# Multi-head attention block followed by a routed two-choice mixture-of-experts layer

A Trainium2 kernel in raw Bass, and a series of changes to it. Each change is traced through the code, then its result is given.

The kernel runs eight batches of 512 tokens through attention in a software pipeline of four head groups per batch with eight slots each. In a second phase eight experts process the dispatched rows. TensorE writes transposes and matmuls into PSUM banks. Banks 6 and 7 are shared by the uses listed in `SHARED`, which the Scalar and Vector engines copy out, while Pool splits operands, normalises and issues the indirect DMAs, and SP issues most of the plain loads and stores. The engines run independent instruction streams, and each hand-over is ordered by a counting semaphore such as `full[name]`, `done[name]`, `y_full` or `y_bias`. In the expert phase most buffers come in pairs indexed by `r`, the parity of the expert, and a last loop adds the two expert rows of each token to the attention output.

## The inputs

The reference program's inputs, by name, type and shape:

~~~text
L0_attn_x: float32 [8, 512, 128]
L0_attn_w_att_val: float32 [16, 8, 8]
L0_attn_wv_w: float32 [128, 128]
L0_attn_wv_b: float32 [128]
L0_attn_out_w: float32 [128, 128]
L0_attn_out_b: float32 [128]
L0_ffn_rw1: float32 [128, 512]
L0_ffn_rb1: float32 [512]
L0_ffn_rw2: float32 [512, 8]
L0_ffn_rb2: float32 [8]
L0_ffn_ew1: float32 [8, 128, 512]
L0_ffn_eb1: float32 [8, 512]
L0_ffn_ew2: float32 [8, 512, 128]
L0_ffn_eb2: float32 [8, 128]
~~~

## The kernel

This version passes the check below. Parts that the changes do not touch are left out, as marked.

~~~python
from contextlib import ExitStack
import concourse.bass as bass
from concourse import mybir
F32 = mybir.dt.float32
BF16 = mybir.dt.bfloat16
I32 = mybir.dt.int32
U32 = mybir.dt.uint32
ALU = mybir.AluOpType
ACT = mybir.ActivationFunctionType
AXIS = mybir.AxisListType
P = 128
NB, T, C = 8, 512, 128
NH, D = 16, 8
TT = T // P
HG = 4
GB = NH // HG
NG = NB * GB
STACK = 64
PARTS = 6
MROW = PARTS * D
NE, CAP, HID = 8, 512, 512
HC = HID // P
NTOK = NB * T
REC = C + 2
SCALE = float(D) ** -0.5
EPS = 1e-5
DROPPED = float(1 << 20)
SLOTS = 8
UNITS = HG * TT
BANK_PLAIN, BANK_ACC, BANK_SHARED = 3, 5, 6
SHARED = [
    (0, 0, "kT", 2, 0, 0), (0, 2, "qT", 2, 0, 0), (0, 3, "avT", -1, 0, 0), (0, 4, "oT", -1, 1, 0),
    (0, 5, "out", -1, 1, 0), (0, 6, "mT", 1, 0, 0), (0, 7, "zT", 1, 1, 0),
    (1, 0, "kT", 2, 0, 0), (1, 1, "qv", 1, 2, 0), (1, 2, "qT", 2, 0, 0), (1, 3, "avT", -1, 0, 0),
    (1, 4, "qv", 1, 2, 1), (1, 4, "yT", -1, 1, 0), (1, 5, "hid", -1, 4, 0), (1, 6, "mT", 1, 0, 0),
    (1, 7, "hid", -1, 4, 1),
    (2, 0, "kT", 2, 0, 0), (2, 0, "hid", -1, 4, 2), (2, 1, "hid", -1, 4, 3), (2, 2, "qT", 2, 0, 0),
    (2, 3, "avT", -1, 0, 0), (2, 4, "logT", -1, 1, 0), (2, 5, "logit", -1, 1, 0), (2, 6, "mT", 1, 0, 0),
    (3, 0, "kT", 2, 0, 0), (3, 2, "qT", 2, 0, 0), (3, 3, "avT", -1, 0, 0), (3, 4, "rank", -1, 1, 0),
    (3, 6, "mT", 1, 0, 0),
]
USES = ("kT", "qT", "mT", "avT", "oT", "zT", "qv", "out", "yT", "hid", "logT", "logit", "rank")
def live(i, n):
    return not isinstance(i, int) or 0 <= i < n
def need(eng, sem, count):
    if not isinstance(count, int) or count > 0:
        eng.wait_ge(sem, count)
def use_index(b, use):
    g, _, _, off, per, _ = use
    return b + off if per else GB * b + g + off
def use_exists(b, use):
    return live(use_index(b, use), NB if use[4] else NG)
def use_count(b, use):
    i = use_index(b, use)
    return i * use[4] + use[5] + 1 if use[4] else i + 1
def use_before(b, k):
    for back in range(4):
        for n in reversed(range(k if back == 0 else len(SHARED))):
            if use_exists(b - back, SHARED[n]) and use_bank(b - back, n) == use_bank(b, k):
                return SHARED[n][2], use_count(b - back, SHARED[n])
    return None
def use_bank(b, k):
    name, o = SHARED[k][2], SHARED[k][5]
    if isinstance(b, int) and (b, name) == (NB, "hid"):
        return o
    return BANK_SHARED + k % 2
def bank_named(name):
    return use_bank(0, [use[2] for use in SHARED].index(name))
def score_bank(n):
    return 1 if n == GB * UNITS - 1 else n % 3
def scores_before(b, n):
    m = n - 1
    while score_bank(m % (GB * UNITS)) != score_bank(n):
        m -= 1
    return GB * UNITS * b + m + 1
def half(i):
    return i // 2
def run_batches(eng, body):
    body(-1)
    body(0)
    body(1)
    with eng.Fori(2, NB - 2) as b:
        body(b)
    body(NB - 2)
    body(NB - 1)
    body(NB)
def build(nc, x, w_att, wv_w, wv_b, out_w, out_b, rw1, rb1, rw2, rb2, ew1, eb1, ew2, eb2, out):
    rec_d = nc.dram_tensor("dispatched_rows", (NE * CAP, REC), F32).ap()
    y_d = nc.dram_tensor("expert_rows", (2 * NTOK, C), F32).ap()
# ... lines 90 to 93 left out
    with ExitStack() as ctx:
        def sb(name, shape, dt=F32):
            return ctx.enter_context(nc.sbuf_tensor(name, shape, dt))
        def sem(name):
            return ctx.enter_context(nc.semaphore(name))
# ... lines 99 to 163 left out
        slot_f = sb("slot_f", [P, 2, TT, 1])
        slot = sb("slot", [P, 2, TT, 1], I32)
        dest = sb("dest", [P, TT, 2])
        blank = sb("blank", [P, 1, TT, REC])
        rec_l = [sb(f"rec_l{i}", [P, TT, REC]) for i in range(2)]
        w1 = [sb(f"w1_{i}", [P, HID]) for i in range(2)]
        w2 = [sb(f"w2_{i}", [P, HC, C]) for i in range(2)]
        b2 = [sb(f"b2_{i}", [P, 1, C]) for i in range(2)]
        meta = [sb(f"meta{i}", [P, TT, 2]) for i in range(2)]
        yb = [sb(f"yb{i}", [P, TT, C]) for i in range(2)]
        xT = [sb(f"xT{i}", [P, CAP]) for i in range(2)]
        hT = [sb(f"hT{i}", [P, HC, CAP]) for i in range(2)]
        y = [sb(f"y{i}", [P, TT, C]) for i in range(2)]
        f_y = [probs[:, i, 0:2, :].rearrange("p k (t c) -> p k t c", t=TT) for i in range(2)]
        f_s = [probs[:, i, 2, :].rearrange("p (t c) -> p t c", t=TT) for i in range(2)]
        f_o = [probs[:, i, 3, :].rearrange("p (t c) -> p t c", t=TT) for i in range(2)]
        ps = ctx.enter_context(nc.psum_tensor("ps", [P, 8, 512], F32))
        plain = [ps[:, BANK_PLAIN + i, :] for i in range(2)]
        acc = ps[:, BANK_ACC, :]
        att_in, raw_in, loaded = sem("att_in"), sem("raw_in"), sem("loaded")
        xa_in, xb_in, x2_out = sem("xa_in"), sem("xb_in"), sem("x2_out")
        blank_out, rec_out = sem("blank_out"), sem("rec_out")
        pool_c, dve_c, act_c, pe_c = sem("pool_c"), sem("dve_c"), sem("act_c"), sem("pe_c")
        pool_waits, dve_waits = sem("pool_waits"), sem("dve_waits")
        kT_done_2 = sem("kT_done_2")
        full = {n: sem(f"{n}_full") for n in USES}
        done = {n: sem(f"{n}_done") for n in USES}
# ... lines 191 to 202 left out
        def two(name):
            return [sem(f"{name}{r}") for r in range(2)]
# ... lines 205 to 212 left out
        def _(sp):
# ... lines 214 to 216 left out
            sp.dma_start(w_raw[:, 1, :], out_w).then_inc(raw_in, 16)
            sp.dma_start(b_raw[0:NE * HC, :], eb1.rearrange("e (c p) -> (e c) p", p=P)).then_inc(raw_in, 16)
            sp.dma_start(b_raw[NE * HC:NE * HC + HC, :], rb1.rearrange("(c p) -> c p", p=P)).then_inc(raw_in, 16)
            sp.wait_ge(pool_c, 1)
            sp.dma_start(rw2_s[:, :, 0:NE], rw2.rearrange("(c p) e -> p c e", p=P)).then_inc(loaded, 16)
            def weights_2(e, r):
                sp.dma_start(w2[r][:, :, :], ew2[e].rearrange("(c p) n -> p c n", p=P)).then_inc(w_in[r], 16)
                sp.dma_start(b2[r][:, :, :], eb2[bass.ds(e, 1), :].rearrange("(a b) c -> a b c", a=1)
                             .broadcast_to([P, 1, C])).then_inc(w_in[r], 16)
            def prepare():
                sp.dma_start(rec_d.rearrange("(p e n) r -> p e n r", p=P, n=TT),
                             blank[:, :, :, :].broadcast_to([P, NE, TT, REC])).then_inc(blank_out, 16)
                for k in range(2):
                    for b in range(NB):
                        sp.dma_start(y_v[k, b], blank[:, 0, :, 0:C]).then_inc(blank_out, 16)
                for r in range(2):
                    sp.dma_start(w1[r][:, :], ew1[r]).then_inc(w_in[r], 16)
                    weights_2(r, r)
            def batch(b):
# ... lines 236 to 239 left out
                if live(f, NB):
                    need(sp, z_done, f)
                    sp.dma_start(x_a[:, :, :], x_in[f]).then_inc(xa_in, 16)
                if isinstance(b, int) and b == 0:
                    prepare()
                if live(k, NB):
                    sp.wait_ge(done["out"], k + 1)
                    sp.dma_start(x2_all[:, bass.ds(k, 1), :, :], x2[:, :, :]).then_inc(x2_out, 16)
            run_batches(sp, batch)
            def rows(e, r):
                need(sp, xT_full, e - 1)
                need(sp, meta_done, e - 1)
                sp.dma_start(rec_l[r][:, :, :], rec_v[e]).then_inc(rl_in[r], 16)
            def expert(e, r):
                rows(e, r)
                need(sp, h_full, HC * (e - 1))
                sp.dma_start(w1[r][:, :], ew1[e]).then_inc(w_in[r], 16)
                need(sp, y_bias, e - 1)
                weights_2(e, r)
            sp.wait_ge(rec_out, 16 * 2 * TT * NB)
            rows(0, 0)
            rows(1, 1)
            with sp.Fori(1, NE // 2) as i:
                expert(2 * i, 0)
                expert(2 * i + 1, 1)
            def finish(c, r):
                need(sp, f_sum, c - 1)
                sp.dma_start(f_y[r][:, 0, :, :], y_v[0, c]).then_inc(f_in[r], 16)
                sp.dma_start(f_y[r][:, 1, :, :], y_v[1, c]).then_inc(f_in[r], 16)
            for r in range(2):
                sp.wait_ge(y_out[r], 16 * TT * NE // 2)
            finish(0, 0)
            finish(1, 1)
# ... lines 273 to 278 left out
        def _(pe):
# ... lines 280 to 283 left out
            pe.transpose(ps[:, 0, 2 * P:2 * P + NE * HC + HC], b_raw[:, :],
                         ident[0:NE * HC + HC, 0:NE * HC + HC]).then_inc(pe_c, 1)
            pe.wait_ge(act_c, 1)
            pe.wait_ge(pool_c, 2)
            pe.wait_ge(loaded, 16 * 5)
            pe.wait_ge(dve_c, 2)
            def scores(b, G, g, j):
                st, pair = j // 2, j % 2
                if j == 0:
                    need(pe, done["mT"], G + 1)
                for i in range(2):
                    n = UNITS * g + 2 * j + i
                    need(pe, exp_done, scores_before(b, n))
                    pe.matmul(ps[:, score_bank(n), :], ks[g][:, 2 * pair + i, st * P:(st + 1) * P],
                              qm[g % 2][:, pair, :], start=True, stop=True).then_inc(score_full, 1)
            def values(G, g, st):
                if st == 0:
                    need(pe, av_out, G)
                    need(pe, v_done, G + 1)
                need(pe, exp_done, UNITS * G + HG * (st + 1))
                for h in range(HG):
                    mm = pe.matmul(acc[32 * h:32 * h + 32, :], va[g][:, st, h, :], probs[:, st, h, :],
                                   start=(st == 0), stop=(st == TT - 1))
                mm.then_inc(av_part, 1)
            def plain_scores(X, gx, u):
                tt, h = u // HG, u % HG
                if u == 0:
                    need(pe, done["kT"], X + 1)
                    need(pe, kT_done_2, X + 1)
                    need(pe, done["qT"], X + 1)
                need(pe, max_done, TT * HG * X + u - 1)
                pe.matmul(plain[u % 2], qs[gx % 2][:, h // 2, tt * P:(tt + 1) * P],
                          ks[gx % 4][:, h, :], start=True, stop=True).then_inc(plain_full, 1)
            def stack_transposes(shared, src):
                for pair in range(2):
                    for tt in range(TT):
                        n = pair * TT + tt
                        mm = pe.transpose(shared.bitcast(BF16)[:, n * P:(n + 1) * P],
                                          src[:, tt, 2 * pair:2 * pair + 2, :].rearrange("p h c -> p (h c)"),
                                          identb[:, :])
                return mm
            def token_transposes(shared, tile):
                for tt in range(TT):
                    mm = pe.transpose(shared[:, tt * P:(tt + 1) * P], tile(tt), ident[:, :])
                return mm
            def shared_use(b, k):
# ... lines 330 to 383 left out
                elif name == "rank":
                    need(pe, mask_done, i + 1)
                    for n, w in enumerate((before, onesb)):
                        for tt in range(TT):
                            mm = pe.matmul(shared[:, n * NE:(n + 1) * NE], w[:, :], mask[:, tt, :],
                                           start=(tt == 0), stop=(tt == TT - 1))
                mm.then_inc(full[name], 1)
            def batch(b):
                for g in range(GB):
                    G = GB * b + g
# ... lines 394 to 410 left out
                            for k in uses:
                                shared_use(b, k)
            run_batches(pe, batch)
            def rows_T(e, r):
                pe.wait_ge(rl_in[r], 16 * (half(e) + 1))
                need(pe, xT_done, e - 1)
                for n in range(TT):
                    mm = pe.transpose(ps[:, r, n * P:(n + 1) * P], rec_l[r][:, n, 0:C], ident[:, :])
                mm.then_inc(xT_full, 1)
            def first(e, r, chunks):
                pe.wait_ge(w_in[r], 48 * (half(e) + 1))
                pe.wait_ge(xT_done, e + 1)
                for c in chunks:
                    need(pe, h_act if c < 2 else h_dve, 2 * (e - 1) + c % 2 + 1)
                    pe.matmul(ps[:, 2 + c, :], w1[r][:, c * P:(c + 1) * P], xT[r][:, :],
                              start=True, stop=True).then_inc(h_full, 1)
            def second(e, r):
                pe.wait_ge(h_act, 2 * (e + 1))
                pe.wait_ge(h_dve, 2 * (e + 1))
                need(pe, y_bias, e - 1)
                for n in range(TT):
                    for c in range(HC):
                        mm = pe.matmul(ps[:, 6 + r, n * C:(n + 1) * C], hT[r][:, c, n * P:(n + 1) * P],
                                       w2[r][:, c, :], start=(c == 0), stop=(c == HC - 1))
                mm.then_inc(y_full, 1)
            def expert(e, r, last=False):
                first(e, r, (0, 1))
                second(e - 1, 1 - r)
                first(e, r, (2, 3))
                if not last:
                    rows_T(e + 1, 1 - r)
            pe.wait_ge(exp_done, UNITS * NG)
            pe.wait_ge(max_done, TT * HG * NG)
            pe.wait_ge(av_out, NG)
            pe.wait_ge(done["rank"], NB)
            rows_T(0, 0)
            first(0, 0, range(HC))
            rows_T(1, 1)
            expert(1, 1)
            with pe.Fori(1, NE // 2 - 1) as i:
                expert(2 * i, 0)
                expert(2 * i + 1, 1)
            expert(NE - 2, 0)
            expert(NE - 1, 1, last=True)
            second(NE - 1, 1)
        @block.scalar
        def _(act):
            def load(dst, src):
                act.dma_start(dst, src).then_inc(loaded, 16)
            load(bv_row[:, :], wv_b.rearrange("(a c) -> a c", a=1).broadcast_to([P, C]))
            load(bo_row[:, :], out_b.rearrange("(a c) -> a c", a=1).broadcast_to([P, C]))
            load(rw1_s[:, :], rw1)
            load(rb2_row[:, :], rb2.rearrange("(a c) -> a c", a=1).broadcast_to([P, NE]))
            act.wait_ge(pool_c, 1)
            act.activation(identb[:, :], ident[:, :], ACT.Copy)
            act.wait_ge(pe_c, 1)
            act.activation(w_qv[:, 1, :], ps[:, 0, 0:P], ACT.Copy)
            act.activation(w_out[:, :], ps[:, 0, P:2 * P], ACT.Copy)
            act.activation(b_hid[:, :], ps[:, 0, 2 * P:2 * P + NE * HC + HC], ACT.Copy).then_inc(act_c, 1)
            act.wait_ge(act_c, 1)
            act.wait_ge(dve_c, 2)
            def exps(G, g, j):
                st, pair = j // 2, j % 2
                need(act, av_part, TT * (G - 1) + st + 1)
                for i in range(2):
                    act.wait_ge(score_full, UNITS * G + 2 * j + i + 1)
                    act.activation(probs[:, st, 2 * pair + i, :], ps[:, score_bank(UNITS * g + 2 * j + i), :],
                                   ACT.Exp, scale=SCALE).then_inc(exp_done, 1)
            def read_out(b, k):
                use = SHARED[k]
                g, _, name, off, _, o = use
                i = use_index(b, use)
                dst, func, bias = None, ACT.Copy, 0.0
                src = ps[:, use_bank(b, k), :]
                if name == "kT":
                    dst = ks[(g + off) % 4][0:STACK, 0:HG:2, :]
                    src = src.bitcast(BF16)[0:STACK, :].rearrange("p (a t) -> p a t", a=2)
                    need(act, score_full, UNITS * (i - 3))
                elif name == "qT":
                    dst, src = qs[(g + off) % 2][:, :, :].rearrange("p a t -> p (a t)"), src.bitcast(BF16)
                    need(act, plain_full, TT * HG * (i - 1))
                elif name == "mT":
                    dst, src = qm[(g + off) % 2][:, :, :].rearrange("p a t -> p (a t)"), src.bitcast(BF16)
                    need(act, score_full, UNITS * (i - 1))
                elif name == "oT":
                    dst = oT[:, :]
                    need(act, full["out"], i)
                elif name == "zT":
                    dst = zT[:, :]
                    need(act, full["qv"], 2 * i)
                elif name == "yT":
                    dst = yT[:, :]
                    need(act, full["hid"], HC * i)
                elif name == "qv":
                    dst = qv[:, 2 * o:2 * o + 2, :, :].rearrange("p t a c -> p (t a c)")
                    need(act, split_done, GB * i)
                    need(act, v_done, GB * i)
                elif name == "hid":
                    dst, func, bias = hid[:, o, :], ACT.Relu, b_hid[:, NE * HC + o:NE * HC + o + 1]
                    need(act, full["logT"], i)
                elif name == "logT":
                    dst = logT[:, :]
                    need(act, full["logit"], i)
                else:
                    return
                act.wait_ge(full[name], use_count(b, use))
                act.activation(dst, src, func, bias=bias).then_inc(done[name], 1)
            def batch(b):
                for g in range(GB):
                    G = GB * b + g
                    for j in range(SLOTS):
                        if live(G, NG):
                            exps(G, g, j)
                        if j == 1 and live(G - 1, NG):
                            act.wait_ge(av_part, TT * G)
                            need(act, full["avT"], G - 1)
                            act.activation(av[:, :], acc, ACT.Copy).then_inc(av_out, 1)
                        for k, use in enumerate(SHARED):
                            if use[0:2] == (g, j) and use_exists(b, use):
                                read_out(b, k)
                        if (g, j) == (3, 2) and live(b - 1, NB):
                            act.wait_ge(gap_done, b)
                            act.activation(e_gap[:, :], gap[:, :], ACT.Exp).then_inc(egap_done, 1)
            run_batches(act, batch)
            def expert(e, r):
                act.wait_ge(xT_full, e + 1)
                act.activation(xT[r][:, :], ps[:, r, :], ACT.Copy).then_inc(xT_done, 1)
                need(act, y_full, e - 1)
                for c in range(2):
                    act.wait_ge(h_full, HC * e + c + 1)
                    act.activation(hT[r][:, c, :], ps[:, 2 + c, :], ACT.Relu,
                                   bias=b_hid[:, bass.ds(HC * e + c, 1)]).then_inc(h_act, 1)
            expert(0, 0)
            expert(1, 1)
            with act.Fori(1, NE // 2) as i:
                expert(2 * i, 0)
                expert(2 * i + 1, 1)
            def store(c, r):
                act.wait_ge(f_done, c + 1)
                act.dma_start(out_v[c], f_o[r][:, :, :]).then_inc(done_out[r], 16)
            with act.Fori(0, NB // 2) as i:
                store(2 * i, 0)
                store(2 * i + 1, 1)
        @block.vector
        def _(v):
# ... lines 556 to 561 left out
            def fill_keys_and_values():
                for i in range(4):
                    v.memset(ks[i][:, :, :], 0.0)
                    v.memset(va[i][:, :, :, D + 1:32], 0.0)
                    ins = v.memset(va[i][:, :, :, D:D + 1], 1.0)
                ins.then_inc(dve_c, 1)
            def statistics(part, src, stat, mv, q, i, ready):
                if part < 2:
                    for tt in (2 * part, 2 * part + 1):
                        v.bn_stats(stat[:, tt, :], src[:, tt, :]).then_inc(q, 1)
                    return
                for tt in range(TT):
                    v.wait_ge(q, TT * i + tt + 1)
                    if not isinstance(i, int):
                        v.sem_inc(dve_waits, 1)
                    a = v.bn_aggr(mv[:, tt, :], stat[:, tt, :])
                a.then_inc(ready, 1)
            def read_out(b, k):
                use = SHARED[k]
                g, _, name, off, _, _ = use
                i = use_index(b, use)
                shared = ps[:, use_bank(b, k), :]
                shared_b = shared.bitcast(BF16)
                if name == "kT":
                    need(v, score_full, UNITS * (i - 3))
                    v.wait_ge(full["kT"], i + 1)
                    v.tensor_copy(ks[(g + off) % 4][STACK:P, 1:HG:2, :],
                                  shared_b[STACK:P, :].rearrange("p (a t) -> p a t", a=2)).then_inc(kT_done_2, 1)
                elif name == "avT":
                    t4 = shared.rearrange("p (t h c) -> p t h c", t=TT, h=HG)
                    v.wait_ge(full["avT"], i + 1)
                    v.reciprocal(inv_sum[:, :, :, :], t4[:, :, :, D:D + 1]).then_inc(inv_q, 1)
                    v.wait_ge(inv_q, i + 1)
                    if (g + off) % GB == 0:
                        need(v, full["oT"], b + (g + off) // GB)
                    h0 = HG * ((g + off) % GB)
                    v.tensor_tensor(o_tok[:, :, h0:h0 + HG, :], t4[:, :, :, 0:D],
                                    inv_sum[:, :, :, :].broadcast_to([P, TT, HG, D]), ALU.mult)\
                     .then_inc(done["avT"], 1)
                elif name == "out":
                    v.wait_ge(xbo_done, i + 1)
                    need(v, x2_out, 16 * i)
                    need(v, y_norm, i)
                    v.wait_ge(full["out"], i + 1)
                    v.tensor_tensor(x2[:, :, :].rearrange("p t c -> p (t c)"), shared,
                                    x_bo[:, :, :].rearrange("p t c -> p (t c)"), ALU.add)\
                     .then_inc(done["out"], 1)
            CHAIN = 24
            def route(i, h):
                n = CHAIN * i + (0, 0, 0, 1, 2, 3, 4, 5, 6, 7, 8, 9, 10, 11, 11, 12, 13, 15, 17, 19, 21, 23)[h]
                def step(ins):
                    nonlocal n
                    n += 1
                    ins.then_inc(route_q, 1)
                def last():
                    v.wait_ge(route_q, n)
                def largest(k):
                    step(v.tensor_reduce(top[:, k, :, :], logits[:, :, :], AXIS.X, ALU.max))
                def at_largest(k):
                    step(v.tensor_tensor(tmp[:, :, :], logits[:, :, :], top[:, k, :, :].broadcast_to([P, TT, NE]),
                                         ALU.is_equal))
                def numbered(k):
                    step(v.tensor_tensor(tmp[:, :, :], tmp[:, :, :], falling[:, :, :].broadcast_to([P, TT, NE]),
                                         ALU.mult))
                def first_place(k):
                    step(v.tensor_reduce(pick[:, k, :, :], tmp[:, :, :], AXIS.X, ALU.max))
                def one_hot(k):
                    step(v.tensor_tensor(chosen[:, k, :, :], falling[:, :, :].broadcast_to([P, TT, NE]),
                                         pick[:, k, :, :].broadcast_to([P, TT, NE]), ALU.is_equal))
                if h == 1:
                    v.wait_ge(pool_c, 3)
                    v.wait_ge(full["logit"], i + 1)
                    need(v, egap_done, i)
                    v.tensor_tensor(logits[:, :, :],
                                    ps[:, bank_named("logit"), 0:TT * NE].rearrange("p (t e) -> p t e", t=TT),
                                    rb2_row[:, :].rearrange("p (a e) -> p a e", a=1).broadcast_to([P, TT, NE]),
                                    ALU.add).then_inc(done["logit"], 1)
                elif h == 2:
                    v.wait_ge(done["logit"], i + 1)
                    largest(0)
                elif h in (3, 9):
# ... lines 643 to 674 left out
                elif h == 16:
# ... lines 676 to 678 left out
                    step(v.tensor_tensor(rec[:, :, 1, C], e_gap[:, :], den[:, :], ALU.mult))
                    v.wait_ge(full["rank"], i + 1)
                    v.tensor_tensor(pos[:, 0, :], ps[:, bank_named("rank"), 0:NE], taken[:, :], ALU.add)
                    v.tensor_tensor(taken[:, :], ps[:, bank_named("rank"), NE:2 * NE], taken[:, :], ALU.add)\
                     .then_inc(done["rank"], 1)
                elif h == 17:
                    v.wait_ge(done["rank"], i + 1)
                    step(v.tensor_tensor(pos[:, 1, :], pos[:, 0, :], mask[:, 0, :], ALU.add))
                    last()
# ... lines 688 to 703 left out
                elif h == 21:
                    last()
                    step(v.tensor_reduce(slot_f[:, :, :, :], slot_e[:, :, :, :], AXIS.X, ALU.add))
                    last()
                    v.tensor_copy(slot[:, :, :, :], slot_f[:, :, :, :]).then_inc(route_done, 1)
            def maximum(X, gx, u):
                if u == 0:
                    need(v, m_done, X - 1)
                v.wait_ge(plain_full, TT * HG * X + u + 1)
                v.tensor_reduce(neg_max[gx % 2][:, u // HG, u % HG, :], plain[u % 2], AXIS.X,
                                ALU.max, negate=True).then_inc(max_done, 1)
            def side_work(b, g, h):
                if g == 1 and live(b + 2, NB) and 4 <= h < 7:
                    if h == 4:
                        v.wait_ge(xa_in, 16 * (b + 3))
                        v.wait_ge(z_done, b + 2)
                    statistics(h - 4, x_a, stat_a, mv_a, st_q, b + 2, stat_a_done)
                if g == 0 and live(b - 1, NB) and 12 <= h < 15:
                    if h == 12:
                        v.wait_ge(done["out"], b)
                    statistics(h - 12, x2, stat_b, mv_b, st2_q, b - 1, stat_b_done)
                if (g, h) >= (2, 11) and live(b - 1, NB):
                    route(b - 1, h - 10 if g == 2 else h + 6)
            def batch(b):
                for g in range(GB):
                    G = GB * b + g
                    for j in range(SLOTS):
                        X, gx = (G + 1, g + 1) if j < 4 else (G + 2, g + 2)
                        if live(X, NG):
                            maximum(X, gx, (2 * j + 8) % 16)
                        uses = [k for k, use in enumerate(SHARED) if use[0:2] == (g, j) and use_exists(b, use)]
                        if j % 2 == 0:
                            for k in uses:
# ... lines 737 to 742 left out
                            for k in uses:
                                read_out(b, k)
            v.wait_ge(xa_in, 16)
            for part in range(3):
                statistics(part, x_a, stat_a, mv_a, st_q, 0, stat_a_done)
            fill_keys_and_values()
            v.wait_ge(dve_c, 2)
            v.wait_ge(loaded, 16 * 5)
            run_batches(v, batch)
            def expert(e, r):
                need(v, y_full, e - 1)
                for c in range(2, HC):
                    v.wait_ge(h_full, HC * e + c + 1)
                    v.tensor_scalar(hT[r][:, c, :], ps[:, 2 + c, :], b_hid[:, bass.ds(HC * e + c, 1)], 0.0,
                                    ALU.add, ALU.max).then_inc(h_dve, 1)
            def weigh(e, r):
                need(v, y_out[r], 16 * TT * (half(e)))
                v.wait_ge(meta_done, e + 1)
                v.wait_ge(y_full, e + 1)
                v.tensor_tensor(yb[r][:, :, :], ps[:, 6 + r, :].rearrange("p (t c) -> p t c", t=TT),
                                b2[r][:, :, :].broadcast_to([P, TT, C]), ALU.add).then_inc(y_bias, 1)
                v.wait_ge(y_bias, e + 1)
                for n in range(TT):
                    v.tensor_tensor(y[r][:, n, :], yb[r][:, n, :],
                                    meta[r][:, n, 0:1].broadcast_to([P, C]), ALU.mult).then_inc(y_done, 1)
            expert(0, 0)
            weigh(0, 0)
            expert(1, 1)
            with v.Fori(1, NE // 2) as i:
                for r in range(2):
                    weigh(2 * i + r - 1, 1 - r)
                    expert(2 * i + r, r)
            weigh(NE - 1, 1)
            v.wait_ge(x2_out, 16 * NB)
            def finish(c, r):
                v.wait_ge(f_in[r], 32 * (half(c) + 1))
                v.tensor_tensor(f_s[r][:, :, :], f_y[r][:, 0, :, :], f_y[r][:, 1, :, :], ALU.add).then_inc(f_sum, 1)
                v.wait_ge(f_sum, c + 1)
                need(v, done_out[r], 16 * half(c))
                v.tensor_tensor(f_o[r][:, :, :], x2_all[:, bass.ds(c, 1), :, :].rearrange("p a t c -> p (a t) c"),
                                f_s[r][:, :, :], ALU.add).then_inc(f_done, 1)
            finish(0, 0)
            finish(1, 1)
# ... lines 786 to 789 left out
        def _(pool):
            q = 0
            def quiet(ins):
                nonlocal q
                q += 1
                ins.then_inc(set_q, 1)
                pool.wait_ge(set_q, q)
# ... lines 797 to 813 left out
            def router_constants():
# ... lines 815 to 825 left out
                pool.iota(dest[:, :, :], pattern=[[1, TT], [NTOK, 2]], base=0, channel_multiplier=TT,
                          allow_small_or_imprecise_dtypes=True).then_inc(pool_c, 1)
                pool.wait_ge(pool_c, 3)
            SET = q + 6
            def hold(semaphore, count):
                need(pool, semaphore, count)
                if not isinstance(count, int):
                    pool.sem_inc(pool_waits, 1)
            def split(X, gx, batches):
# ... lines 835 to 839 left out
                for n, (src, dst, first, second, ready) in enumerate((
# ... lines 841 to 851 left out
                    st = stage[:, n, :, :, :]
                    pool.tensor_scalar(st, s, 1.0, 0.0, ALU.mult, ALU.add).then_inc(split_q, 1)
                    hold(split_q, base + 3 * n + 1)
                    st3 = st.rearrange("p t h (a d) -> p (t h) a d", a=1)
# ... lines 856 to 863 left out
            def values(X, gx):
                i = gx % GB
                need(pool, dve_c, 2)
                need(pool, loaded, 16 * 5)
                hold(av_part, TT * (X - 3))
                for tt in range(TT):
                    ins = pool.tensor_tensor(
                        va[i][:, tt, :, 0:D],
                        qv[:, tt, 1, :].rearrange("p (h d) -> p h d", d=D)[:, HG * i:HG * i + HG, :],
                        bv_row[:, :].rearrange("p (h d) -> p h d", d=D)[:, HG * i:HG * i + HG, :], ALU.add)
                ins.then_inc(v_done, 1)
            def maxima(X, gx):
                i = gx % GB
                m = neg_max[gx % 2]
                hold(full["qT"], X + 1)
                hold(max_done, TT * HG * (X + 1))
                pool.tensor_scalar(qa[i][:, :, :, MROW:MROW + 1], m[:, :, :, :], 1.0, 0.0, ALU.mult, ALU.add)\
                    .then_inc(split_m, 1)
                hold(split_m, SET + X + 1)
                pool.tensor_tensor(qa[i][:, :, :, MROW + 1:MROW + 2], m[:, :, :, :],
                                   qa[i][:, :, :, MROW:MROW + 1], ALU.subtract).then_inc(m_done, 1)
            def normalise(mv, ln, sem_q, i, out_of, src, ready):
                pool.tensor_scalar(ln[:, 0, :], mv[:, :, 1], 1.0, EPS, ALU.mult, ALU.add).then_inc(sem_q, 1)
                pool.tensor_scalar(ln[:, 2, :], mv[:, :, 0], -1.0, 0.0, ALU.mult, ALU.add).then_inc(sem_q, 1)
                hold(sem_q, 3 * i + 2)
                pool.tensor_tensor(ln[:, 1, :], ln[:, 0, :], neg_half[:, :], ALU.pow).then_inc(sem_q, 1)
                hold(sem_q, 3 * i + 3)
                for tt in range(TT):
                    ins = pool.tensor_scalar(out_of(tt), src(tt), ln[:, 2, tt:tt + 1], ln[:, 1, tt:tt + 1],
                                             ALU.add, ALU.mult)
                ins.then_inc(ready, 1)
            def dispatch(k, tiles):
                hold(route_done, k + 1)
                hold(blank_out, 16 * (1 + 2 * NB))
                for tt in tiles:
                    for c in range(2):
                        pool.indirect_dma_start(
                            out=rec_d, out_offset=bass.IndirectOffsetOnAxis(
                                ap=slot[:, c, tt, :].bitcast(U32), axis=0),
                            in_=rec[:, tt, c, :], in_offset=None, bounds_check=NE * CAP - 1,
                            oob_is_err=False).then_inc(rec_out, 16)
            def batch(b):
                for g in range(GB):
                    G = GB * b + g
                    def next_split(X, gx):
                        if live(X, NG):
                            hold(z_done, b + gx // GB + 1)
                            split(X, gx, b + gx // GB + 1)
                    def next_maxima():
                        if live(G + 1, NG):
                            maxima(G + 1, g + 1)
# ... lines 915 to 931 left out
                    elif g == 1:
                        if live(b - 1, NB):
# ... lines 934 to 939 left out
                            pool.tensor_scalar(rec[:, :, :, C + 1].bitcast(I32), dest[:, :, :], 1.0, 0.0,
                                               ALU.mult, ALU.add).then_inc(dest_q, 1)
                            hold(dest_q, 2 * k + 1)
                            pool.tensor_scalar(dest[:, :, :], dest[:, :, :], 1.0, float(T), ALU.mult, ALU.add)\
# ... lines 944 to 954 left out
                    if live(G + 3, NG):
                        values(G + 3, g + 3)
                    if g == 2 and live(b, NB):
                        hold(xb_in, 16 * (b + 1))
                        hold(done["out"], b)
                        pool.tensor_tensor(x_bo[:, :, :], x_b[:, :, :],
                                           bo_row[:, :].rearrange("p (a c) -> p a c", a=1).broadcast_to([P, TT, C]),
                                           ALU.add).then_inc(xbo_done, 1)
            run_batches(pool, batch)
            dispatch(NB - 1, range(TT))
            def scatter(e, r):
                for n in range(TT):
                    hold(y_done, TT * e + n + 1)
                    pool.indirect_dma_start(
                        out=y_d, out_offset=bass.IndirectOffsetOnAxis(
                            ap=meta[r][:, n, 1:2].bitcast(U32), axis=0),
                        in_=y[r][:, n, :], in_offset=None, bounds_check=2 * NTOK - 1,
                        oob_is_err=False).then_inc(y_out[r], 16)
            def routing_of(e, r):
                hold(rl_in[r], 16 * (half(e) + 1))
                hold(y_out[r], 16 * TT * half(e))
                pool.tensor_copy(meta[r][:, :, :].bitcast(I32), rec_l[r][:, :, C:C + 2].bitcast(I32))\
                    .then_inc(meta_done, 1)
                hold(meta_done, e + 1)
            routing_of(0, 0)
            routing_of(1, 1)
            scatter(0, 0)
            scatter(1, 1)
# ... lines 983 to 986 left out
_INS = ['L0_attn_x', 'L0_attn_w_att_val', 'L0_attn_wv_w', 'L0_attn_wv_b', 'L0_attn_out_w', 'L0_attn_out_b',
        'L0_ffn_rw1', 'L0_ffn_rb1', 'L0_ffn_rw2', 'L0_ffn_rb2', 'L0_ffn_ew1', 'L0_ffn_eb1', 'L0_ffn_ew2',
        'L0_ffn_eb2']
_OUTS = [((NB, T, C), 'float32')]
def kernel(**inputs):
# ... lines 992 to 997 left out
    for name in _INS:
        a = _np.ascontiguousarray(inputs[name])
        arrays[f"in_{name}_dram"] = a
        args.append(nc.dram_tensor(f"in_{name}_dram", a.shape, _mybir.dt.from_np(a.dtype), kind="ExternalInput").ap())
    for i, (shape, dtype) in enumerate(_OUTS):
        dt = _mybir.dt.from_np(_np.dtype(dtype))
        args.append(nc.dram_tensor(f"out_{i}_dram", shape, dt, kind="ExternalOutput").ap())
# ... lines 1005 to 1009 left out
~~~

## The check

Each version is built for the chip and then run in the instruction-level simulator with its race detector on. The run must end, and the outputs must be finite and agree with the reference within bounds. A version can fail by a data race (a PSUM bank conflict among them), a semaphore race, a deadlock, NaN or inf, wrong values, a read of memory that it has not written, or a refusal by the build. The simulator fills memory that was never written with NaN and refuses most reads of bytes that still belong to an earlier tile.

## Change 1, to the kernel above

~~~diff
--- before.py
+++ after.py
@@ -27,6 +27,7 @@
 DROPPED = float(1 << 20)
 SLOTS = 8
 UNITS = HG * TT
+BUSY = (0,)
 BANK_PLAIN, BANK_ACC, BANK_SHARED = 3, 5, 6
 SHARED = [
     (0, 0, "kT", 2, 0, 0), (0, 2, "qT", 2, 0, 0), (0, 3, "avT", -1, 0, 0), (0, 4, "oT", -1, 1, 0),
@@ -170,7 +171,7 @@
         w2 = [sb(f"w2_{i}", [P, HC, C]) for i in range(2)]
         b2 = [sb(f"b2_{i}", [P, 1, C]) for i in range(2)]
         meta = [sb(f"meta{i}", [P, TT, 2]) for i in range(2)]
-        yb = [sb(f"yb{i}", [P, TT, C]) for i in range(2)]
+        yb = sb("yb", [P, TT, C])
         xT = [sb(f"xT{i}", [P, CAP]) for i in range(2)]
         hT = [sb(f"hT{i}", [P, HC, CAP]) for i in range(2)]
         y = [sb(f"y{i}", [P, TT, C]) for i in range(2)]
@@ -417,10 +418,10 @@
                 for n in range(TT):
                     mm = pe.transpose(ps[:, r, n * P:(n + 1) * P], rec_l[r][:, n, 0:C], ident[:, :])
                 mm.then_inc(xT_full, 1)
-            def first(e, r, chunks):
+            def first(e, r):
                 pe.wait_ge(w_in[r], 48 * (half(e) + 1))
                 pe.wait_ge(xT_done, e + 1)
-                for c in chunks:
+                for c in range(HC):
                     need(pe, h_act if c < 2 else h_dve, 2 * (e - 1) + c % 2 + 1)
                     pe.matmul(ps[:, 2 + c, :], w1[r][:, c * P:(c + 1) * P], xT[r][:, :],
                               start=True, stop=True).then_inc(h_full, 1)
@@ -444,14 +445,15 @@
             pe.wait_ge(av_out, NG)
             pe.wait_ge(done["rank"], NB)
             rows_T(0, 0)
-            first(0, 0, range(HC))
+            first(0, 0)
             rows_T(1, 1)
-            expert(1, 1)
-            with pe.Fori(1, NE // 2 - 1) as i:
-                expert(2 * i, 0)
-                expert(2 * i + 1, 1)
-            expert(NE - 2, 0)
-            expert(NE - 1, 1, last=True)
+            second(0, 0)
+            first(1, 1)
+            with pe.Fori(1, NE // 2) as i:
+                for r in range(2):
+                    rows_T(2 * i + r, r)
+                    second(2 * i + r - 1, 1 - r)
+                    first(2 * i + r, r)
             second(NE - 1, 1)
         @block.scalar
         def _(act):
@@ -486,12 +488,14 @@
                     dst = ks[(g + off) % 4][0:STACK, 0:HG:2, :]
                     src = src.bitcast(BF16)[0:STACK, :].rearrange("p (a t) -> p a t", a=2)
                     need(act, score_full, UNITS * (i - 3))
+                    if g in BUSY:
+                        act.wait_ge(full[name], i + 1)
+                        act.activation(ks[(g + off) % 4][STACK:P, 1:HG:2, :],
+                                       ps[STACK:P, use_bank(b, k), :].bitcast(BF16)
+                                       .rearrange("p (a t) -> p a t", a=2), ACT.Copy).then_inc(kT_done_2, 1)
                 elif name == "qT":
                     dst, src = qs[(g + off) % 2][:, :, :].rearrange("p a t -> p (a t)"), src.bitcast(BF16)
                     need(act, plain_full, TT * HG * (i - 1))
-                elif name == "mT":
-                    dst, src = qm[(g + off) % 2][:, :, :].rearrange("p a t -> p (a t)"), src.bitcast(BF16)
-                    need(act, score_full, UNITS * (i - 1))
                 elif name == "oT":
                     dst = oT[:, :]
                     need(act, full["out"], i)
@@ -582,11 +586,16 @@
                 i = use_index(b, use)
                 shared = ps[:, use_bank(b, k), :]
                 shared_b = shared.bitcast(BF16)
-                if name == "kT":
+                if name == "kT" and g not in BUSY:
                     need(v, score_full, UNITS * (i - 3))
                     v.wait_ge(full["kT"], i + 1)
                     v.tensor_copy(ks[(g + off) % 4][STACK:P, 1:HG:2, :],
                                   shared_b[STACK:P, :].rearrange("p (a t) -> p a t", a=2)).then_inc(kT_done_2, 1)
+                elif name == "mT":
+                    need(v, score_full, UNITS * (i - 1))
+                    v.wait_ge(full["mT"], i + 1)
+                    v.tensor_copy(qm[(g + off) % 2][:, :, :].rearrange("p a t -> p (a t)"), shared_b)\
+                     .then_inc(done["mT"], 1)
                 elif name == "avT":
                     t4 = shared.rearrange("p (t h c) -> p t h c", t=TT, h=HG)
                     v.wait_ge(full["avT"], i + 1)
@@ -756,15 +765,15 @@
                     v.tensor_scalar(hT[r][:, c, :], ps[:, 2 + c, :], b_hid[:, bass.ds(HC * e + c, 1)], 0.0,
                                     ALU.add, ALU.max).then_inc(h_dve, 1)
             def weigh(e, r):
+                v.wait_ge(y_full, e + 1)
+                need(v, y_done, e)
+                v.tensor_tensor(yb[:, :, :], ps[:, 6 + r, :].rearrange("p (t c) -> p t c", t=TT),
+                                b2[r][:, :, :].broadcast_to([P, TT, C]), ALU.add).then_inc(y_bias, 1)
                 need(v, y_out[r], 16 * TT * (half(e)))
+                v.wait_ge(y_bias, e + 1)
                 v.wait_ge(meta_done, e + 1)
-                v.wait_ge(y_full, e + 1)
-                v.tensor_tensor(yb[r][:, :, :], ps[:, 6 + r, :].rearrange("p (t c) -> p t c", t=TT),
-                                b2[r][:, :, :].broadcast_to([P, TT, C]), ALU.add).then_inc(y_bias, 1)
-                v.wait_ge(y_bias, e + 1)
-                for n in range(TT):
-                    v.tensor_tensor(y[r][:, n, :], yb[r][:, n, :],
-                                    meta[r][:, n, 0:1].broadcast_to([P, C]), ALU.mult).then_inc(y_done, 1)
+                v.tensor_tensor(y[r][:, :, :], yb[:, :, :], meta[r][:, :, 0:1].broadcast_to([P, TT, C]),
+                                ALU.mult).then_inc(y_done, 1)
             expert(0, 0)
             weigh(0, 0)
             expert(1, 1)
@@ -963,8 +972,8 @@
             run_batches(pool, batch)
             dispatch(NB - 1, range(TT))
             def scatter(e, r):
+                hold(y_done, e + 1)
                 for n in range(TT):
-                    hold(y_done, TT * e + n + 1)
                     pool.indirect_dma_start(
                         out=y_d, out_offset=bass.IndirectOffsetOnAxis(
                             ap=meta[r][:, n, 1:2].bitcast(U32), axis=0),
~~~

The change moves the `mT` copy to the Vector engine and group 0's second `kT` copy to the Scalar engine, keeps one `yb`, reorders TensorE's expert loop and counts `y_done` once per expert. Two things are to be checked: whether `kT_done_2`, raised from two engines, reaches each count only after the copies it stands for, and whether `yb` is rewritten only after its multiply has finished.

Group 0's `kT` use has index `i = 4*b + 2` and Scalar raises `kT_done_2` there. `if name == "kT" and g not in BUSY:` leaves groups 1 to 3 to Vector, so each use adds one. At slot 4 of group G Vector runs `maximum` with `X = G + 2`, `u = 0`, and that matmul waited `need(pe, kT_done_2, X + 1)`. Vector therefore enters group G + 1 with the count at least G + 3. Before Scalar's use i, `exps` waits for scores of group i - 2, and those wait for `done["mT"]` at i - 1. Vector alone raises it, at slot 6 of group i - 3, past the slot 4 where the count had reached i. Each increment thus lands on a count that already covers all earlier uses.

In `weigh`, the one multiply per expert raises `y_done` by 1, and the experts run in order. `need(v, y_done, e)` before the add means multiplies 0 to e - 1 have finished reading `yb`. The multiply itself waits for `y_bias` at e + 1, and Pool's `scatter` for `y_done` at e + 1.

Verdict: it passes the check.

Result: the version passed the check.

## Change 2, to the kernel above

~~~diff
--- before.py
+++ after.py
@@ -254,7 +254,7 @@
                 rows(e, r)
                 need(sp, h_full, HC * (e - 1))
                 sp.dma_start(w1[r][:, :], ew1[e]).then_inc(w_in[r], 16)
-                need(sp, y_bias, e - 1)
+                need(sp, y_bias, TT * (e - 1))
                 weights_2(e, r)
             sp.wait_ge(rec_out, 16 * 2 * TT * NB)
             rows(0, 0)
@@ -427,12 +427,12 @@
             def second(e, r):
                 pe.wait_ge(h_act, 2 * (e + 1))
                 pe.wait_ge(h_dve, 2 * (e + 1))
-                need(pe, y_bias, e - 1)
+                need(pe, y_bias, TT * (e - 1))
                 for n in range(TT):
                     for c in range(HC):
                         mm = pe.matmul(ps[:, 6 + r, n * C:(n + 1) * C], hT[r][:, c, n * P:(n + 1) * P],
                                        w2[r][:, c, :], start=(c == 0), stop=(c == HC - 1))
-                mm.then_inc(y_full, 1)
+                    mm.then_inc(y_full, 1)
             def expert(e, r, last=False):
                 first(e, r, (0, 1))
                 second(e - 1, 1 - r)
@@ -535,7 +535,7 @@
             def expert(e, r):
                 act.wait_ge(xT_full, e + 1)
                 act.activation(xT[r][:, :], ps[:, r, :], ACT.Copy).then_inc(xT_done, 1)
-                need(act, y_full, e - 1)
+                need(act, y_full, TT * (e - 1))
                 for c in range(2):
                     act.wait_ge(h_full, HC * e + c + 1)
                     act.activation(hT[r][:, c, :], ps[:, 2 + c, :], ACT.Relu,
@@ -750,7 +750,7 @@
             v.wait_ge(loaded, 16 * 5)
             run_batches(v, batch)
             def expert(e, r):
-                need(v, y_full, e - 1)
+                need(v, y_full, TT * (e - 1))
                 for c in range(2, HC):
                     v.wait_ge(h_full, HC * e + c + 1)
                     v.tensor_scalar(hT[r][:, c, :], ps[:, 2 + c, :], b_hid[:, bass.ds(HC * e + c, 1)], 0.0,
@@ -758,11 +758,12 @@
             def weigh(e, r):
                 need(v, y_out[r], 16 * TT * (half(e)))
                 v.wait_ge(meta_done, e + 1)
-                v.wait_ge(y_full, e + 1)
-                v.tensor_tensor(yb[r][:, :, :], ps[:, 6 + r, :].rearrange("p (t c) -> p t c", t=TT),
-                                b2[r][:, :, :].broadcast_to([P, TT, C]), ALU.add).then_inc(y_bias, 1)
-                v.wait_ge(y_bias, e + 1)
                 for n in range(TT):
+                    v.wait_ge(y_full, TT * e + n + 1)
+                    v.tensor_tensor(yb[r][:, n, :], ps[:, 6 + r, n * C:(n + 1) * C], b2[r][:, 0, :], ALU.add)\
+                     .then_inc(y_bias, 1)
+                for n in range(TT):
+                    v.wait_ge(y_bias, TT * e + n + 1)
                     v.tensor_tensor(y[r][:, n, :], yb[r][:, n, :],
                                     meta[r][:, n, 0:1].broadcast_to([P, C]), ALU.mult).then_inc(y_done, 1)
             expert(0, 0)
~~~

The change signals `y_full` and `y_bias` once per token tile instead of once per expert, adds the bias tile by tile in `weigh`, and scales the other waits by `TT`. Two things are to be checked: whether the Vector engine reads `ps[:, 6 + r, :]` only when TensorE is not writing that bank, and whether every wait on `y_full` and `y_bias` matches the new counts.

`second(e, r)` writes four slices of 128 fp32 columns, 512 bytes each, so its outputs fill exactly the one 2 KiB bank `ps[:, 6 + r, :]`. `mm.then_inc(y_full, 1)` now stands inside the `n` loop. For expert 0 the fourth of sixteen matmuls raises `y_full` to 1, and twelve more follow into columns 128 to 511 of bank 6 with no wait between them. In `weigh(0, 0)`, `v.wait_ge(y_full, TT * e + n + 1)` passes at 1, and the add reads columns 0 to 127 of bank 6 on all partitions. No line orders that read against the twelve remaining writes. The Trainium skill's PSUM page says a TensorE write and a VectorE read collide on one bank and quadrant even at disjoint columns.

Both semaphores now rise by `TT` per expert. `TT * (e - 1)` on SP and TensorE stands for all adds of experts 0 to e - 2. Scalar's and Vector's `y_full` waits are scaled alike, and the multiply waits for its own tile. The counts agree, but they release the reader while the writer still uses its bank, which is a data race.

Verdict: it fails with a data race.

Result: the version failed with a data race.

~~~text
PsumBankConflict: PSUM bank conflict (core 0): DVE READ(ps) and the earlier PE WRITE(ps) both use PSUM bank 6, partitions 0-31, and nothing orders them: the earlier instruction is PE instruction #2783 and engine DVE is only synchronized with PE instructions through #2773. Two engines may not access one 2048-byte PSUM bank within the same 32-partition quadrant at the same time, reads included and whether or not their bytes overlap (here partitions 0-127 on PE and 0-127 on DVE): the bank is one single-ported RAM per partition and the hardware does not arbitrate. On trn2 the NEFF runs to completion and NRT reports TRAINIUM_NC_ERROR_TYPE_PSUM_COLLISION (NRT_EXEC_COMPLETED_WITH_ERR, code 1004), a colliding read can return corrupted data and a colliding Activation or DVE write is mostly dropped; measured for every pairing of a PE write, an Activation read or write and a DVE read or write in one block, clean across quadrants and across banks. Order the two with a semaphore wait, or put them on different banks. (neuron-cc's scheduler fences such pairs, in a pass concourse does not run; Tile serializes the accesses to each PSUM bank.)
[cut]
~~~

## Change 3, to the kernel above

~~~diff
--- before.py
+++ after.py
@@ -427,7 +427,7 @@
             def second(e, r):
                 pe.wait_ge(h_act, 2 * (e + 1))
                 pe.wait_ge(h_dve, 2 * (e + 1))
-                need(pe, y_bias, e - 1)
+                need(pe, y_bias, TT * (e - 1))
                 for n in range(TT):
                     for c in range(HC):
                         mm = pe.matmul(ps[:, 6 + r, n * C:(n + 1) * C], hT[r][:, c, n * P:(n + 1) * P],
~~~

The change makes TensorE's `second` wait for `y_bias` to reach `TT * (e - 1)` instead of `e - 1` before its matmuls. Two things are to be checked: whether the increments in `weigh` can bring `y_bias` to that count while `second(e, r)` is waiting, and whether the wait keeps `ps[:, 6 + r, :]` from being overwritten before its earlier contents are read.

`weigh(e, r)` raises `y_bias` once per expert, so after experts 0 and 1 it stands at 2. For `second(0, 0)` and `second(1, 1)` the target `TT * (e - 1)` is -4 and 0, which holds nothing. `second(2, 0)`, called from `expert(3, 1)`, waits for 4. The next increment belongs to `weigh(2, 0)`, whose add stands behind `v.wait_ge(y_full, e + 1)`, a wait for 3. `y_full` is 2, and its third increment is on the last matmul of `second(2, 0)`, behind the wait for 4. TensorE waits for Vector and Vector waits for TensorE. Scalar then stops in its `expert(4, 0)` at `xT_full` 5, since `rows_T(4, 0)` is queued behind `second(2, 0)`, and SP stops at `need(sp, y_bias, e - 1)` for 3.

Bank 6 last held the output of `second(0, 0)`, read by the add of `weigh(0, 0)`, which brings `y_bias` to 1. A count of 4 covers that read, so no overwrite comes too early. The matmuls behind the wait are simply never issued, and the machine deadlocks.

Verdict: it deadlocks.

Result: the version deadlocked.

~~~text
DeadlockException: Deadlock detected!
simulate(): machine quiescent with 46 timeline(s) still parked — deadlock:
  core 0 I-163: parked on SemWait { wait: SyncWait { sync_type: semaphore, id: 181, ant_name: Some("y_bias"), wait_mode: sem_ge_reg, wait_value: None, wait_reg: Some("SP_tmp_145") }, receive_overhead_ns: 0 }
  core 0 I-3586: parked on DeviceAcquire { device: Engine { engine: PE, component: WAIT_STAGE }, role: OTHER, parts: DeviceParts { mask: 65535, mode: 0 } }
  core 0 I-3586: parked on SemWait { wait: SyncWait { sync_type: semaphore, id: 181, ant_name: Some("y_bias"), wait_mode: sem_ge_reg, wait_value: None, wait_reg: Some("PE_tmp_3583") }, receive_overhead_ns: 29 }
  core 0 I-3587: parked on DeviceAcquire { device: Engine { engine: PE, component: WAIT_STAGE }, role: OTHER, parts: DeviceParts { mask: 65535, mode: 0 } }
[cut]
~~~
